# A change to a kernel

A Trainium2 kernel in raw Bass. Each change is traced through the code before it is run; then its result is given, and at the end why.

## The kernel

This version passes the check below. Parts that the changes do not touch are left out, as marked.

~~~python
from contextlib import ExitStack
import concourse.bass as bass
from concourse import mybir
P = 128
TILE = 128
# ... lines 6 to 11 stand in the diff
ACT = mybir.ActivationFunctionType
# ... lines 13 to 22 stand in the diff
    NG = attr.shape[0]
    CW = CHUNK * P
    RW = CHUNK * D
    BANK = 512
    COLS = NT * P + WINDOW
    GROUP_LANDED = 16 * TILES
    SHIFT = WINDOW.bit_length() - 1
# ... lines 30 to 35 stand in the diff
            return ctx.enter_context(nc.sbuf_tensor(name, shape, dt))
        def sem(name):
            return ctx.enter_context(nc.semaphore(name))
        tables = [nc.dram_tensor(f"table{k}", [NT * P, D], F32).ap() for k in range(3)]
# ... lines 40 to 69 stand in the diff
            at_[0] += n
            return arena[:, at_[0] - n:at_[0]]
        dst_i = scratch(NG * TILES).bitcast(I32)
        span = scratch(2 * NG)
        span_all = scratch(2 * NG)
        windows_i = scratch(NG).bitcast(I32)
        windows = scratch(NG)
        visits = scratch(NG)
        assert at_[0] <= COLS
        last, minus_first = span_all[:, 0:NG], span_all[:, NG:2 * NG]
        ident = sb("ident", [P, P])
        eps = sb("eps", [P, 1])
# ... lines 82 to 88 left out
        b2a_col = sb("b2a_col", [D, 1])
        w2b_b = sb("w2b_b", [D + 1, D])
# ... lines 91 to 96 stand in the diff
        plan_step = sem("plan_step")
        spans_reduced = sem("spans_reduced")
        plan_ready = sem("plan_ready")
# ... lines 100 to 105 stand in the diff
        hit_built = [sem(f"hit_built{k}") for k in range(3)]
        scattered = [sem(f"scattered{k}") for k in range(3)]
        summed = [sem(f"summed{k}") for k in range(3)]
        attr_loaded = [sem(f"attr_loaded{r}") for r in range(RING)]
        multiplied = sem("multiplied")
        msg_ready = sem("msg_ready")
        msg_used = sem("msg_used")
        sums_staged = [sem(f"sums_staged{k}") for k in range(2)]
        sums_turned = [sem(f"sums_turned{k}") for k in range(2)]
        sums_taken = [sem(f"sums_taken{k}") for k in range(2)]
# ... lines 116 to 131 left out
        def over_groups(eng, body):
            with eng.Fori(0, NG // RING) as n:
                for r in range(RING):
                    body(n * RING + r, n, r)
            for r in range(NG % RING):
                body(NG // RING * RING + r, NG // RING, r)
# ... lines 138 to 141 left out
        def group_plan(eng, g):
            first = eng.value_load(plan[0:1, bass.ds(g, 1), 0:1], min_val=0, max_val=n_nodes)
            count = eng.value_load(plan[0:1, bass.ds(g, 1), 1:2], min_val=1, max_val=n_nodes // WINDOW + 1)
# ... lines 145 to 150 stand in the diff
            return dram.rearrange("(c t p) d -> c p t d", p=P, t=CHUNK)[bass.ds(c, 1)]\
                .rearrange("c p t d -> (c p) t d")
        def rows_at(buffer, c):
            return buffer[:, bass.ds(c * CHUNK, CHUNK), :]
        def flat(buffer):
            return buffer[:].rearrange("p t d -> p (t d)")
        block = ctx.enter_context(nc.Block())
        @block.sync
# ... lines 159 to 165 stand in the diff
                (w_node[:], w1a[0:D, :]), (b1a_all[:], b1a.rearrange("(a d) -> a d", a=1).to_broadcast([P, D])),
                (w1b_b[0:D, :], w1b), (w1b_b[D:D + 1, :], b1b.rearrange("(a d) -> a d", a=1)),
# ... lines 168 to 170 left out
            ):
                sp.dma_start(here, there).then_inc(weights_loaded, 16)
            sp.wait_ge(norm_step[0], 6)
            sp.dma_start(tiled(tables[0]), rows[:]).then_inc(table_stored[0], 16)
# ... lines 175 to 180 stand in the diff
                             rows_at(table_rows.rearrange("p (t d) -> p t d", d=D), c))\
                    .then_inc(table_stored[2], 16)
            def load_attr(g, n, r):
                sp.wait_ge(multiplied, g + 1)
# ... lines 185 to 195 left out
            if REST:
                sp.dma_start(out[FULL * P:n_nodes, :], rows[0:REST, FULL, :]).then_inc(stored, 16)
            sp.wait_ge(stored, 16 * (whole + (FULL > whole * CHUNK) + (REST > 0)))
        @block.gpsimd
# ... lines 200 to 212 stand in the diff
                    pool.wait_ge(indices_staged[k], g + 1)
                    pool.nop(nofuse=True)
                    for j in range(TILES):
                        pool.indirect_dma_start(
# ... lines 217 to 223 stand in the diff
                act.wait_ge(norm_step[k], 5)
                nc.scalar.activation(col_b[:], col_a[:], ACT.Sqrt, bias=eps[:], scale=1.0 / D)\
# ... lines 226 to 232 stand in the diff
                    act.wait_ge(slot_free[k], g + 3)
                    act.nop(nofuse=True)
                    nc.scalar.copy(staged[:, r, :],
                                   flat(src_all)[:, bass.ds((g + RING) * TILES, TILES)])\
                        .then_inc(indices_staged[k], 1)
                    if k == 2:
                        act.wait_ge(msg_used, g + 1)
# ... lines 240 to 258 stand in the diff
            stage_sums(1)
            deviation(1)
            act.wait_ge(norm_step[1], 6)
            def stage_h(c, b):
                act.wait_ge(h_turned, c + 1)
                act.nop(nofuse=True)
                nc.scalar.copy(stage_r[:, b, :], flat(rows)[:, bass.ds(c * RW, RW)]).then_inc(h_staged, 1)
                act.wait_ge(h_turned, c + 3)
                act.wait_ge(projected, c + 1)
                nc.scalar.copy(h_t[:], psum[0:D, 0:CW]).then_inc(h_copied, 1)
# ... lines 269 to 275 stand in the diff
                nc.scalar.copy(stage_r[:, b, :], flat(rows)[:, bass.ds(c * RW, RW)]).then_inc(l_staged, 1)
                act.wait_ge(l_turned, c + 3)
                act.wait_ge(l_hidden, c + 1)
                nc.scalar.copy(h_t[:], bank(4, CW)[0:D, :]).then_inc(l_copied, 1)
# ... lines 280 to 285 left out
        def _(pe):
            def scatter(k, g, values, width):
                first, count, before = group_plan(pe, g)
                with pe.Fori(0, count) as v:
# ... lines 290 to 292 left out
                    for j in range(TILES):
                        mm = pe.matmul(bank(2, WINDOW)[0:width, :], values[:, j, 0:width], hit[:, j, :],
                                       start=(j == 0), stop=(j == TILES - 1))
                    mm.then_inc(scattered[k], 1)
            def by_banks(matmul):
                for a in range(0, CW, BANK):
# ... lines 299 to 312 stand in the diff
                    pe.wait_ge(sums_taken[k], c + 1)
                    pe.nop(nofuse=True)
                    for t in range(CHUNK):
                        mm = pe.transpose(bank(b)[:, t * D:(t + 1) * D], stage_t[:, b, t * P:(t + 1) * P],
# ... lines 317 to 322 left out
            def project(c, b):
# ... lines 324 to 326 left out
                for t in range(CHUNK):
                    mm = pe.transpose(psum[0:D, t * P:(t + 1) * P], stage_r[:, b, t * D:(t + 1) * D], ident[:])
# ... lines 329 to 332 left out
                for t in range(CHUNK):
                    mm = pe.matmul(bank(2 + b)[:, t * D:(t + 1) * D], h_t[:, t * P:(t + 1) * P], w_node[:],
# ... lines 335 to 340 stand in the diff
                pe.wait_ge(slot_free[2], g + 1)
                for j in range(TILES // 2):
                    mm = pe.matmul(bank(r % 2)[:, j * P:(j + 1) * P],
                                   attr_ring[:, r, j * TILE:(j + 1) * TILE], w_attr[:], start=True, stop=True)
                mm.then_inc(multiplied, 1)
# ... lines 346 to 352 stand in the diff
            def layer(c, b):
                pe.wait_ge(l_rows, c + 1)
# ... lines 355 to 384 left out
        def _(dve):
            def norm(k):
# ... lines 387 to 402 left out
                nc.vector.scalar_tensor_tensor(out=rows[:], in0=rows3, scalar=0.0, in1=spread(col_a),
                                               op0=ALU.max, op1=ALU.mult).then_inc(norm_step[k], 1)
            nc.vector.memset(w_attr[:], 0.0).then_inc(consts, 1)
# ... lines 406 to 454 stand in the diff
                        dve.wait_ge(multiplied, g + 1 + RING)
                        dve.wait_ge(gathered[2][r], GROUP_LANDED * (n + 1))
                        dve.wait_ge(msg_ready, g + 1)
# ... lines 458 to 485 stand in the diff
                    dve.nop(nofuse=True)
                    turned = bank(b, RW).rearrange("p (t d) -> p t d", d=D)
                    if k == 0:
                        nc.vector.tensor_copy(rows_at(rows, c), turned).then_inc(sums_taken[0], 1)
                    else:
                        nc.vector.tensor_tensor(rows_at(x_rows, c), rows_at(x_rows, c), turned, ALU.add)\
                            .then_inc(sums_taken[1], 1)
                over_chunks(dve, take)
            dve.wait_ge(sums_taken[1], NCH + 2)
# ... lines 495 to 500 stand in the diff
                nc.vector.tensor_tensor(rows_at(table_rows.rearrange("p (t d) -> p t d", d=D), c),
                                        bank(2 + b, RW).rearrange("p (t d) -> p t d", d=D),
# ... lines 503 to 525 left out
def kernel(x, src, dst, edge_attr_64, L1_gnn_u, L1_gnn_w1a, L1_gnn_b1a, L1_gnn_w1b, L1_gnn_b1b,
# ... lines 527 to 531 left out
    n_nodes, d = x.shape
# ... lines 533 to 535 left out
    n_pad = groups * TILE * TILES - n_edges
# ... lines 537 to 548 stand in the diff
    }
# ... lines 550 to 557 left out
~~~

## The check

Each version is built for the chip and then run in the instruction-level simulator with its race detector on. The run must end, and the outputs must be finite and agree with the reference within bounds. A version can fail by a data race, a semaphore race, a deadlock, NaN or inf, wrong values, a read of memory that it has not written, or a refusal by the build. The simulator fills memory that was never written with NaN and refuses most reads of bytes that still belong to an earlier tile.

## Change 1, to the kernel above

~~~diff
--- before.py
+++ after.py
@@ -6,6 +6,12 @@
 TILES = 8
 RING = 4
 WINDOW = 64
+SPAN = 7
+TPS = 18
+WIDE = 96
+GATHERED = 196
+LAG = 3
+BY_VECTOR = (3, 8, 13)
 CHUNK = 7
 EPS = 1e-5
 ALU = mybir.AluOpType
@@ -13,10 +19,11 @@
 F32 = mybir.dt.float32
 I32 = mybir.dt.int32
 I16 = mybir.dt.int16
+BF16 = mybir.dt.bfloat16
 U32 = mybir.dt.uint32
 AX = mybir.AxisListType
 RMAX = bass.bass_isa.ReduceOp.max
-def gnn_kernel(nc, x, src, dst, attr, w1a, b1a, w1b, b1b, w2a, b2a, w2b, b2b, out):
+def gnn_kernel(nc, x, src, dst, src_c, dst_c, attr, w1a, b1a, w1b, b1b, w2a, b2a, w2b, b2b, out):
     n_nodes, D = out.shape
     NT = x.shape[0] // P
     NCH = NT // CHUNK
@@ -30,6 +37,14 @@
     FULL = n_nodes // P
     REST = n_nodes - FULL * P
     assert NCH * CHUNK == NT and NCH % 2 == 0 and TILES * D <= BANK and RW <= BANK and CW <= 2 * BANK
+    NC = src_c.shape[1]
+    NS = NC // TPS
+    KEYS = SPAN * NT
+    HK = KEYS // 2
+    ACT_TILES = [t for t in range(TPS) if t not in BY_VECTOR]
+    assert NS * TPS == NC and NS % 2 == 0 and NS > 4 and GATHERED >= 2 * NS and GATHERED % RING == 0
+    assert GATHERED * TILES + NC == NG * TILES and HK * 2 == KEYS and HK <= BANK and TPS * SPAN <= P
+    assert RING == 4 and TPS % 2 == 0 and NS <= P
     assert n_nodes < NT * P and WINDOW == 1 << SHIFT and NG % RING and TILE == P
     with ExitStack() as ctx:
         def sb(name, shape, dt=F32):
@@ -40,30 +55,61 @@
         psum = ctx.enter_context(nc.psum_tensor("psum", [P, 8 * BANK], F32))
         def bank(b, width=BANK):
             return psum[:, b * BANK:b * BANK + width]
-        src_all = sb("src_all", [P, NG + RING, TILES], I32)
-        dst_rel = sb("dst_rel", [P, NG, TILES])
-        plan = sb("plan", [P, NG, 4], I32)
-        node_no = sb("node_no", [P, COLS], I16)
+        src_all = sb("src_all", [P, NG + RING, TILES], I16)
+        dst_rel = sb("dst_rel", [P, NG, TILES], I16)
+        plan = sb("plan", [P, NG, 3], I32)
+        number = sb("number", [P, KEYS], I16)
         staged = sb("staged", [P, RING, TILES], U32)
         ring = sb("ring", [P, RING, TILES, D])
-        attr_ring = sb("attr_ring", [P, RING, TILES // 2 * TILE])
+        rel_now = sb("rel_now", [P, TILES])
         hit = sb("hit", [P, TILES, WINDOW])
-        pre = sb("pre", [P, 2, TILES * D])
-        msg = sb("msg", [P, 2, TILES, D + 1])
         tick = sb("tick", [P, 1])
+        tick_i = sb("tick_i", [P, 1], I32)
+        keys = sb("keys", [P, NS + 1, 2, TPS])
+        keys_now = sb("keys_now", [P, 2, 2, TPS])
+        low_ring = sb("low_ring", [P, RING, P], BF16)
+        key_ring = sb("key_ring", [P, RING, KEYS], BF16)
+        slot_node = sb("slot_node", [P, NS])
+        plan_c = sb("plan_c", [P, NS], I32)
+        wide = sb("wide", [P, 1], I32)
+        parts = sb("parts", [P, D])
+        hit_c = sb("hit_c", [P, WIDE])
+        mask = sb("mask", [P, TPS])
+        part_no = sb("part_no", [P, 1])
+        ones = sb("ones", [P, P])
+        limits = sb("limits", [P, 2, 4])
+        col_min = sb("col_min", [P, TPS])
+        col_max = sb("col_max", [P, TPS])
         x_rows = sb("x_rows", [P, NT, D])
         rows = sb("rows", [P, NT, D])
         arena = sb("arena", [P, COLS])
+        thirds = sb("thirds", [P, NT, 3, D], BF16)
         col_a = sb("col_a", [P, NT])
         col_b = sb("col_b", [P, NT])
         stage_t = sb("stage_t", [D, 2, CW])
-        stage_r = sb("stage_r", [P, 2, RW])
-        h_t = sb("h_t", [D, CW])
         inv_count = stage_t[:, 0, :]
         mean_t = stage_t[:, 1, :]
-        hid_t = sb("hid_t", [D + 1, CW])
+        counts = [flat_[:].rearrange("p t d -> p (t d)").bitcast(BF16) for flat_ in (rows, x_rows)]
+        thirds_f = thirds[:].rearrange("p t a d -> p (t a d)").bitcast(F32)
+        used = [0]
+        def in_thirds(n, partitions=P):
+            used[0] += n
+            assert used[0] <= NT * 3 * D // 2
+            return thirds_f[0:partitions, used[0] - n:used[0]]
+        src_i = in_thirds(NG * TILES).bitcast(I32)
+        dst_t = in_thirds(NC)
+        src_t = in_thirds(NC).bitcast(I32)
+        first_t = in_thirds(NC)
+        used[0] = 0
+        attr_ring = in_thirds(RING * TILES // 2 * TILE).rearrange("p (r e) -> p r e", r=RING)
+        pre = in_thirds(2 * TILES * D).rearrange("p (b e) -> p b e", b=2)
+        msg = in_thirds(2 * TILES * (D + 1)).rearrange("p (b t d) -> p b t d", b=2, t=TILES)
+        stage_r = in_thirds(2 * RW).rearrange("p (b e) -> p b e", b=2)
+        h_t = in_thirds(CW, D)
+        hid_t = in_thirds(CW, D + 1)
         sums = arena[0:D + 1, :]
         work = arena[:, 0:NT * D]
+        LIMITS = 24 + -(-TPS // 4)
         table_rows = arena[:, NT * D:2 * NT * D]
         at_ = [NT * D]
         def scratch(n):
@@ -91,6 +137,7 @@
         dst_loaded = sem("dst_loaded")
         x_loaded = sem("x_loaded")
         src_loaded = sem("src_loaded")
+        src_narrowed = sem("src_narrowed")
         weights_loaded = sem("weights_loaded")
         pool_consts = sem("pool_consts")
         consts = sem("consts")
@@ -100,6 +147,25 @@
         norm_step = [sem(f"norm_step{k}") for k in range(2)]
         std_ready = [sem(f"std_ready{k}") for k in range(2)]
         table_stored = [sem(f"table_stored{k}") for k in range(3)]
+        plan_c_step = sem("plan_c_step")
+        tiles_turned = sem("tiles_turned")
+        firsts_spread = sem("firsts_spread")
+        limits_reduced = sem("limits_reduced")
+        src_c_loaded = sem("src_c_loaded")
+        dst_c_loaded = sem("dst_c_loaded")
+        x_again = sem("x_again")
+        late_consts = sem("late_consts")
+        split_step = [sem(f"split_step{k}") for k in range(2)]
+        sweep_done = [sem(f"sweep_done{k}") for k in range(3)]
+        rel_step = [sem(f"rel_step{k}") for k in range(3)]
+        keys_staged = [sem(f"keys_staged{k}") for k in range(2)]
+        marked = [sem(f"marked{k}") for k in range(2)]
+        counted = [sem(f"counted{k}") for k in range(2)]
+        copied_a = [sem(f"copied_a{k}") for k in range(2)]
+        copied_v = [sem(f"copied_v{k}") for k in range(2)]
+        applied = [sem(f"applied{k}") for k in range(2)]
+        parts_ready = [sem(f"parts_ready{k}") for k in range(2)]
+        placed = [sem(f"placed{k}") for k in range(2)]
         indices_staged = [sem(f"indices_staged{k}") for k in range(3)]
         gathered = [[sem(f"gathered{k}_{r}") for r in range(RING)] for k in range(3)]
         slot_free = [sem(f"slot_free{k}") for k in range(3)]
@@ -145,6 +211,36 @@
             before = eng.value_load(plan[0:1, bass.ds(g, 1), 2:3], min_val=0,
                                     max_val=NG * (n_nodes // WINDOW + 1))
             return first, count, before
+        def tile_copied(eng, k, s, t):
+            if t < 0:
+                s, t = s - 1, t + TPS
+            if t in BY_VECTOR:
+                eng.wait_ge(copied_v[k], s * len(BY_VECTOR) + BY_VECTOR.index(t) + 2)
+            else:
+                eng.wait_ge(copied_a[k], s * len(ACT_TILES) + ACT_TILES.index(t) + 2)
+        def sums_before(s):
+            return s * 3 - 2 if not isinstance(s, int) or s > 1 else s + 1
+        def tile_counts(t):
+            return psum[:, t % 2 * 2 * BANK:(t % 2 * 2 + 2) * BANK].rearrange("p (a e) -> p a e", a=2)[:, :, 0:HK]
+        def slot_counts(b, t):
+            return counts[b][:, t * KEYS:(t + 1) * KEYS].rearrange("p (a e) -> p a e", a=2)
+        def over_supertiles(eng, body):
+            for b in range(2):
+                body(b, b, 0)
+            with eng.Fori(1, NS // 2) as n:
+                for b in range(2):
+                    body(n * 2 + b, b, n)
+        def over_late_groups(eng, body):
+            with eng.Fori(NS // 2, GATHERED // RING) as n:
+                for r in range(RING):
+                    body(n * RING + r, n, r)
+            assert NS // 2 < GATHERED // RING
+        def either(eng, narrow, gather_all):
+            flag = eng.value_load(wide[0:1, 0:1], min_val=0, max_val=1)
+            with eng.If(flag == 0):
+                narrow()
+            with eng.Else():
+                gather_all()
         def tiled(dram):
             return dram.rearrange("(t p) d -> p t d", p=P)
         def chunk_of(dram, c):
@@ -159,7 +255,9 @@
         def _(sp):
             sp.dma_start(dst_i, dst).then_inc(dst_loaded, 16)
             sp.dma_start(x_rows[:], tiled(x)).then_inc(x_loaded, 16)
-            sp.dma_start(flat(src_all)[:, 0:NG * TILES], src).then_inc(src_loaded, 16)
+            sp.dma_start(dst_t.bitcast(I32), dst_c).then_inc(dst_c_loaded, 16)
+            sp.dma_start(src_t, src_c).then_inc(src_c_loaded, 16)
+            sp.dma_start(src_i, src).then_inc(src_loaded, 16)
             sp.wait_ge(consts, 1)
             for here, there in (
                 (w_attr[0:D, 0:D], w1a[D:2 * D, :]), (w_attr[D:2 * D, D:2 * D], w1a[D:2 * D, :]),
@@ -175,6 +273,8 @@
             with sp.Fori(0, NCH) as c:
                 sp.wait_ge(sums_taken[0], c + 3)
                 sp.dma_start(chunk_of(tables[1], c), rows_at(rows, c)).then_inc(table_stored[1], 16)
+            sp.wait_ge(sweep_done[1], 1)
+            sp.dma_start(x_rows[:], tiled(x)).then_inc(x_again, 16)
             with sp.Fori(0, NCH) as c:
                 sp.wait_ge(biased, c + 3)
                 sp.dma_start(chunk_of(tables[2], c),
@@ -200,13 +300,23 @@
         def _(pool):
             nc.gpsimd.memset(ident[:], 0.0).then_inc(pool_consts, 1)
             nc.gpsimd.memset(flat(src_all)[:, NG * TILES:], 0).then_inc(pool_consts, 1)
-            nc.gpsimd.iota(node_no[:], pattern=[[1, COLS]], base=0, channel_multiplier=0)\
-                .then_inc(pool_consts, 1)
-            pool.wait_ge(pool_consts, 3)
+            nc.gpsimd.memset(keys[:, NS], 0.0).then_inc(pool_consts, 1)
+            nc.gpsimd.memset(mask[:], 1.0).then_inc(pool_consts, 1)
+            nc.gpsimd.iota(number[:], pattern=[[1, KEYS]], base=0, channel_multiplier=0).then_inc(pool_consts, 1)
+            nc.gpsimd.iota(tick_i[:], pattern=[[0, 1]], base=0, channel_multiplier=1).then_inc(pool_consts, 1)
+            pool.wait_ge(pool_consts, 6)
+            nc.gpsimd.affine_select(out=mask[:], in_=mask[:], compare_op=ALU.is_ge, fill=0.0, base=0,
+                                    pattern=[[-SPAN, TPS]], channel_multiplier=1).then_inc(pool_consts, 1)
+            pool.wait_ge(pool_consts, 7)
+            nc.gpsimd.affine_select(out=mask[:], in_=mask[:], compare_op=ALU.is_ge, fill=0.0, base=SPAN - 1,
+                                    pattern=[[SPAN, TPS]], channel_multiplier=-1).then_inc(pool_consts, 1)
             nc.gpsimd.affine_select(out=ident[:], in_=ident[:], compare_op=ALU.not_equal, fill=1.0, base=0,
                                     pattern=[[-1, P]], channel_multiplier=1).then_inc(pool_consts, 1)
-            pool.wait_ge(plan_step, 4)
+            pool.wait_ge(plan_step, 3)
             nc.gpsimd.partition_all_reduce(span_all, span, P, RMAX).then_inc(spans_reduced, 1)
+            pool.wait_ge(plan_c_step, LIMITS)
+            nc.gpsimd.partition_all_reduce(limits[:, 1], limits[:, 0], P, RMAX).then_inc(limits_reduced, 1)
+            pool.wait_ge(plan_ready, 1)
             for k in range(3):
                 pool.wait_ge(table_stored[k], 16 if k == 0 else 16 * NCH)
                 def gather(g, n, r):
@@ -217,7 +327,14 @@
                             ring[:, r, j, :], None, tables[k],
                             bass.IndirectOffsetOnAxis(ap=staged[:, r, j:j + 1], axis=0),
                         ).then_inc(gathered[k][r], 16)
-                over_groups(pool, gather)
+                def gather_some():
+                    with pool.Fori(0, GATHERED // RING) as n:
+                        for r in range(RING):
+                            gather(n * RING + r, n, r)
+                if k < 2:
+                    either(pool, gather_some, lambda: over_groups(pool, gather))
+                else:
+                    over_groups(pool, gather)
         @block.scalar
         def _(act):
             def deviation(k):
@@ -226,7 +343,7 @@
                     .then_inc(std_ready[k], 1)
             def sweep(k):
                 if k:
-                    act.wait_ge(gathered[k - 1][(NG - 1) % RING], GROUP_LANDED * (NG // RING + 1))
+                    act.wait_ge(sweep_done[k - 1], 1)
                 nc.scalar.copy(staged[:].rearrange("p r t -> p (r t)"), flat(src_all)[:, 0:RING * TILES])\
                     .then_inc(indices_staged[k], RING)
                 def body(g, n, r):
@@ -240,19 +357,57 @@
                         nc.scalar.activation(
                             msg[:, r % 2, :, 0:D], pre[:, r % 2, :].rearrange("p (t d) -> p t d", d=D),
                             ACT.Relu).then_inc(msg_ready, 1)
-                over_groups(act, body)
+                def stage_indices(g, r):
+                    act.wait_ge(scattered[k], g + 1)
+                    act.nop(nofuse=True)
+                    nc.scalar.copy(staged[:, r, :],
+                                   flat(src_all)[:, bass.ds((g + RING) * TILES, TILES)])\
+                        .then_inc(indices_staged[k], 1)
+                def stage_keys(s, b):
+                    if not isinstance(s, int) or s > 1:
+                        act.wait_ge(marked[k], (s - 1) * (2 * TPS))
+                        act.nop(nofuse=True)
+                    nc.scalar.copy(keys_now[:, b].rearrange("p a t -> p (a t)"),
+                                   keys[:, bass.ds(s, 1)].rearrange("p s a t -> p (s a t)"))\
+                        .then_inc(keys_staged[k], 1)
+                def supertile(s, b, n):
+                    stage_keys(s + 1, 1 - b)
+                    for t in range(TPS):
+                        if t in ACT_TILES:
+                            if t == 0 and not (isinstance(s, int) and s < 2):
+                                act.wait_ge(applied[k], s - 1)
+                            act.wait_ge(counted[k], s * TPS + t + 1)
+                            nc.scalar.copy(slot_counts(b, t), tile_counts(t)).then_inc(copied_a[k], 1)
+                        if t == 2 and not (isinstance(s, int) and s == 0):
+                            stage_indices(s * 2 - 1, (2 * b - 1) % RING)
+                        if t == 12:
+                            stage_indices(s * 2, 2 * b)
+                def narrow():
+                    act.wait_ge(split_step[k], 7)
+                    act.wait_ge(table_stored[k], 16 if k == 0 else 16 * NCH)
+                    stage_keys(0, 0)
+                    over_supertiles(act, supertile)
+                    stage_indices(2 * NS - 1, RING - 1)
+                    over_late_groups(act, lambda g, n, r: stage_indices(g, r))
+                if k < 2:
+                    either(act, narrow, lambda: over_groups(act, body))
+                else:
+                    over_groups(act, body)
             def stage_sums(k):
-                act.wait_ge(slot_free[k], NG + 2)
+                act.wait_ge(sweep_done[k], 1)
                 def body(c, b):
                     act.wait_ge(sums_turned[k], c + 1)
                     act.nop(nofuse=True)
                     nc.scalar.activation(stage_t[:, b, :], sums[0:D, bass.ds(c * CW, CW)],
                                          ACT.Relu if k == 0 else ACT.Copy).then_inc(sums_staged[k], 1)
                 over_chunks(act, body)
-            act.wait_ge(consts, 3)
+            act.wait_ge(consts, 2)
             deviation(0)
             act.wait_ge(src_loaded, 16)
-            act.wait_ge(pool_consts, 4)
+            act.wait_ge(pool_consts, 9)
+            nc.scalar.copy(flat(src_all)[:, 0:NG * TILES], src_i).then_inc(src_narrowed, 1)
+            act.wait_ge(src_narrowed, 1)
+            act.wait_ge(plan_ready, 1)
             sweep(0)
             stage_sums(0)
             sweep(1)
@@ -269,7 +424,7 @@
             over_chunks(act, stage_h)
             act.sem_inc(msg_ready, 2)
             sweep(2)
-            act.wait_ge(msg_used, NG + 2)
+            act.wait_ge(sweep_done[2], 1)
             def layer(c, b):
                 act.wait_ge(l_turned, c + 1)
                 act.nop(nofuse=True)
@@ -299,14 +454,80 @@
                     mm = matmul(a, min(CW, a + BANK))
                 return mm
             pe.wait_ge(weights_loaded, 16 * 11)
-            pe.wait_ge(pool_consts, 4)
-            pe.wait_ge(consts, 3)
+            pe.wait_ge(pool_consts, 9)
+            pe.wait_ge(consts, 2)
+            pe.wait_ge(plan_c_step, 1)
+            for q in range(TPS):
+                mm = pe.transpose(psum[0:NS, q * P:(q + 1) * P], dst_t[:, q * NS:(q + 1) * NS], ident[:])
+            mm.then_inc(tiles_turned, 1)
+            pe.wait_ge(plan_c_step, 4)
+            for q in range(0, TPS, 4):
+                cols = min(4, TPS - q) * NS
+                mm = pe.matmul(bank(q // 4, cols), ones[0:NS, :], first_t[0:NS, q * NS:q * NS + cols],
+                               start=True, stop=True)
+            mm.then_inc(firsts_spread, 1)
             pe.wait_ge(plan_ready, 1)
             for k in range(2):
                 def sum_rows(g, n, r):
                     pe.wait_ge(gathered[k][r], GROUP_LANDED * (n + 1))
                     scatter(k, g, ring[:, r], D)
-                over_groups(pe, sum_rows)
+                def place_group(g, n, r, sums_done):
+                    pe.wait_ge(gathered[k][r], GROUP_LANDED * (n + 1))
+                    pe.wait_ge(hit_built[k], g + 1)
+                    pe.wait_ge(summed[k], sums_done)
+                    pe.nop(nofuse=True)
+                    for j in range(TILES):
+                        mm = pe.matmul(bank(6, WINDOW)[0:D, :], ring[:, r, j, :], hit[:, j, :],
+                                       start=(j == 0), stop=(j == TILES - 1))
+                    mm.then_inc(scattered[k], 1)
+                def place_supertile(s, sums_done):
+                    pe.wait_ge(parts_ready[k], s * 2 + 2)
+                    pe.wait_ge(summed[k], sums_done)
+                    pe.nop(nofuse=True)
+                    pe.matmul(bank(7, WIDE)[0:D, :], parts[:], hit_c[:], start=True, stop=True)\
+                        .then_inc(placed[k], 1)
+                def apply(s, b, a, z):
+                    if a == 0:
+                        tile_copied(pe, k, s, BY_VECTOR[-1])
+                        tile_copied(pe, k, s, TPS - 1)
+                        pe.nop(nofuse=True)
+                    weights = counts[b].rearrange("p (s h) -> p s h", h=NT)
+                    for c in range(a, z):
+                        mm = pe.matmul(bank(4 + b, 3 * D), weights[:, :, c],
+                                       thirds[:, c].rearrange("p a d -> p (a d)"),
+                                       start=(c == 0), stop=(c == NT - 1))
+                    if z == NT:
+                        mm.then_inc(applied[k], 1)
+                def supertile(s, b, n):
+                    static = isinstance(s, int)
+                    for t in range(TPS):
+                        pe.wait_ge(marked[k], s * (2 * TPS) + 2 * t + 2)
+                        if not static or s or t >= 2:
+                            tile_copied(pe, k, s, t - 2)
+                        pe.nop(nofuse=True)
+                        slot = (b * TPS + t) % RING
+                        for a in range(2):
+                            mm = pe.matmul(bank(t % 2 * 2 + a, HK), low_ring[:, slot, :],
+                                           key_ring[:, slot, a * HK:(a + 1) * HK], start=True, stop=True)
+                        mm.then_inc(counted[k], 1)
+                        if t >= 1 and not (static and s == 0):
+                            apply(s - 1, 1 - b, NT * (t - 1) // (TPS - 1), NT * t // (TPS - 1))
+                        if t == 3 and not (static and s < 2):
+                            place_supertile(s - 2, sums_before(s) - 1)
+                        if t == 8:
+                            place_group(s * 2, n, 2 * b, sums_before(s) + (0 if static and s == 0 else 1))
+                        if t == TPS - 1:
+                            place_group(s * 2 + 1, n, 2 * b + 1,
+                                        sums_before(s) + (1 if static and s == 0 else 2 if static else 3))
+                def narrow():
+                    pe.wait_ge(split_step[k], 7)
+                    over_supertiles(pe, supertile)
+                    total = sums_before(NS)
+                    apply(NS - 1, 1, 0, NT)
+                    place_supertile(NS - 2, total)
+                    place_supertile(NS - 1, total + 2)
+                    over_late_groups(pe, lambda g, n, r: place_group(g, n, r, g - 2 * NS + total + 3))
+                either(pe, narrow, lambda: over_groups(pe, sum_rows))
                 pe.sem_inc(sums_turned[k], 2)
                 def turn(c, b):
                     pe.wait_ge(sums_staged[k], c + 1)
@@ -335,6 +556,7 @@
                                    start=True, stop=True)
                 mm.then_inc(projected, 1)
             over_chunks(pe, project)
+            pe.wait_ge(late_consts, 1)
             pe.sem_inc(multiplied, RING)
             def messages(g, n, r):
                 pe.wait_ge(attr_loaded[r], 16 * (n + 1))
@@ -346,7 +568,7 @@
                 pe.wait_ge(msg_ready, g + 3)
                 scatter(2, g, msg[:, r % 2], D + 1)
             over_groups(pe, messages)
-            pe.wait_ge(msg_used, NG + 2)
+            pe.wait_ge(sweep_done[2], 1)
             pe.sem_inc(l_turned, 2)
             pe.sem_inc(l_hidden, 1)
             pe.sem_inc(l_out, 1)
@@ -406,49 +628,146 @@
             nc.vector.memset(eps[:], EPS)
             nc.vector.memset(count_all[0:D, :], 0.0)
             nc.vector.memset(count_all[D:D + 1, :], 1.0)
-            nc.vector.memset(hid_t[D:D + 1, :], 1.0)
             nc.vector.memset(tick[:], 0.0)
-            nc.vector.memset(msg[:, :, :, D:D + 1], 1.0).then_inc(consts, 1)
-            dst_f = flat(dst_rel)
-            dve.wait_ge(dst_loaded, 16)
-            nc.vector.tensor_copy(dst_f, dst_i).then_inc(plan_step, 1)
-            dve.wait_ge(plan_step, 1)
-            nc.vector.tensor_reduce(span[:, 0:NG], dst_rel[:], AX.X, ALU.max).then_inc(plan_step, 1)
-            nc.vector.tensor_reduce(windows, dst_rel[:], AX.X, ALU.min).then_inc(plan_step, 1)
-            dve.wait_ge(plan_step, 3)
-            nc.vector.tensor_scalar(span[:, NG:2 * NG], windows, -1.0, None, ALU.mult).then_inc(plan_step, 1)
-            dve.wait_ge(plan_step, 4)
-            nc.vector.tensor_scalar(eps[:], eps[:], 1.0, None, ALU.mult).then_inc(consts, 1)
+            nc.vector.memset(limits[:, 0], 0.0)
+            nc.vector.memset(ones[:], 1.0).then_inc(consts, 1)
             dve.wait_ge(x_loaded, 16)
             norm(0)
+            dst_3 = dst_i.rearrange("p (g t) -> p g t", t=TILES)
+            dve.wait_ge(dst_loaded, 16)
+            nc.vector.tensor_reduce(span[:, 0:NG], dst_3, AX.X, ALU.max).then_inc(plan_step, 1)
+            nc.vector.tensor_reduce(windows, dst_3, AX.X, ALU.min).then_inc(plan_step, 1)
+            dve.wait_ge(plan_step, 2)
+            nc.vector.tensor_scalar(span[:, NG:2 * NG], windows, -1.0, None, ALU.mult).then_inc(plan_step, 1)
+            dve.wait_ge(dst_c_loaded, 16)
+            nc.vector.tensor_copy(dst_t, dst_t.bitcast(I32)).then_inc(plan_c_step, 1)
+            dve.wait_ge(tiles_turned, 1)
+            turned = psum[0:NS, 0:TPS * P].rearrange("p (q e) -> p q e", e=P)
+            nc.vector.tensor_reduce(col_min[0:NS, :], turned, AX.X, ALU.min).then_inc(plan_c_step, 1)
+            nc.vector.tensor_reduce(col_max[0:NS, :], turned, AX.X, ALU.max).then_inc(plan_c_step, 1)
+            dve.wait_ge(plan_c_step, 3)
+            nc.vector.tensor_tensor(first_t[0:NS, :].rearrange("p (q m) -> p q m", q=TPS),
+                                    ident[0:NS, 0:NS].unsqueeze(1).to_broadcast([NS, TPS, NS]),
+                                    col_min[0:NS, :].unsqueeze(2).to_broadcast([NS, TPS, NS]), ALU.mult)\
+                .then_inc(plan_c_step, 1)
+            nc.vector.tensor_tensor(col_max[0:NS, :], col_max[0:NS, :], col_min[0:NS, :], ALU.subtract)\
+                .then_inc(plan_c_step, 1)
+            dve.wait_ge(plan_c_step, 5)
+            nc.vector.tensor_reduce(limits[0:NS, 0, 0:1], col_max[0:NS, :], AX.X, ALU.max).then_inc(plan_c_step, 1)
+            dve.wait_ge(pool_consts, 9)
+            nc.vector.tensor_tensor(col_b[:, 0:TPS], mask[:], number[:, 0:TPS], ALU.mult).then_inc(plan_c_step, 1)
+            dve.wait_ge(plan_c_step, 7)
+            nc.vector.tensor_reduce(part_no[:], col_b[:, 0:TPS], AX.X, ALU.add).then_inc(plan_c_step, 1)
+            dve.wait_ge(plan_c_step, 8)
+            nc.vector.tensor_scalar(part_no[:], part_no[:], -float(SPAN), None, ALU.mult).then_inc(plan_c_step, 1)
+            dve.wait_ge(plan_c_step, 9)
+            nc.vector.tensor_tensor(part_no[:], part_no[:], tick_i[:], ALU.add).then_inc(plan_c_step, 1)
+            dve.wait_ge(firsts_spread, 1)
+            dve.wait_ge(plan_c_step, 10)
+            for q in range(0, TPS, 4):
+                cols = min(4, TPS - q) * NS
+                nc.vector.tensor_copy(first_t[:, q * NS:q * NS + cols], bank(q // 4, cols))\
+                    .then_inc(plan_c_step, 1)
+            at = 10 + -(-TPS // 4)
+            dve.wait_ge(plan_c_step, at)
+            nc.vector.tensor_tensor(dst_t, dst_t, first_t, ALU.subtract).then_inc(plan_c_step, 1)
+            dve.wait_ge(src_c_loaded, 16)
+            keys_low, keys_high = keys[:, 0:NS, 0, :], keys[:, 0:NS, 1, :]
+            nc.vector.tensor_scalar(work[:, 0:NC].bitcast(I32), src_t, P - 1, None, ALU.bitwise_and)\
+                .then_inc(plan_c_step, 1)
+            nc.vector.tensor_scalar(src_t, src_t, P.bit_length() - 1, None, ALU.logical_shift_right)\
+                .then_inc(plan_c_step, 1)
+            dve.wait_ge(plan_c_step, at + 3)
+            nc.vector.tensor_copy(keys_low, work[:, 0:NC].bitcast(I32).rearrange("p (s t) -> p s t", t=TPS))\
+                .then_inc(plan_c_step, 1)
+            nc.vector.scalar_tensor_tensor(out=keys_high, in0=dst_t.rearrange("p (s t) -> p s t", t=TPS),
+                                           scalar=float(NT), in1=src_t.rearrange("p (s t) -> p s t", t=TPS),
+                                           op0=ALU.mult, op1=ALU.add).then_inc(plan_c_step, 1)
+            firsts = first_t.rearrange("p (s t) -> p s t", t=TPS)
+            nc.vector.tensor_tensor(work[:, NC:2 * NC].rearrange("p (s t) -> p s t", t=TPS), firsts,
+                                    mask[:].unsqueeze(1).to_broadcast([P, NS, TPS]), ALU.mult)\
+                .then_inc(plan_c_step, 1)
+            nc.vector.tensor_copy(plan_c[0:1, :], firsts[0:1, :, 0]).then_inc(plan_c_step, 1)
+            dve.wait_ge(plan_c_step, at + 7)
+            nc.vector.tensor_reduce(slot_node[:], work[:, NC:2 * NC].rearrange("p (s t) -> p s t", t=TPS),
+                                    AX.X, ALU.add).then_inc(plan_c_step, 1)
+            dve.wait_ge(plan_c_step, at + 8)
+            nc.vector.tensor_tensor(slot_node[:], slot_node[:], firsts[:, :, 0], ALU.subtract)\
+                .then_inc(plan_c_step, 1)
+            dve.wait_ge(plan_c_step, at + 9)
+            nc.vector.tensor_scalar(slot_node[:], slot_node[:], part_no[:, 0:1], None, ALU.add)\
+                .then_inc(plan_c_step, 1)
+            dve.wait_ge(plan_c_step, at + 10)
+            slots = TPS * SPAN
+            nc.vector.tensor_reduce(limits[0:slots, 0, 1:2], slot_node[0:slots, :], AX.X, ALU.max)\
+                .then_inc(plan_c_step, 1)
+            nc.vector.tensor_reduce(limits[0:slots, 0, 2:3], slot_node[0:slots, :], AX.X, ALU.min)\
+                .then_inc(plan_c_step, 1)
+            dve.wait_ge(plan_c_step, at + 12)
+            nc.vector.tensor_scalar(limits[0:slots, 0, 2:3], limits[0:slots, 0, 2:3], -1.0, None, ALU.mult)\
+                .then_inc(plan_c_step, 1)
             dve.wait_ge(spans_reduced, 1)
-            nc.vector.tensor_tensor(dst_rel[:], dst_rel[:], minus_first.unsqueeze(2).to_broadcast([P, NG, TILES]),
+            nc.vector.tensor_tensor(dst_rel[:], dst_3, minus_first.unsqueeze(2).to_broadcast([P, NG, TILES]),
                                     ALU.add).then_inc(plan_step, 1)
             nc.vector.tensor_tensor(windows_i, last, minus_first, ALU.add).then_inc(plan_step, 1)
-            dve.wait_ge(plan_step, 6)
+            dve.wait_ge(plan_step, 5)
             nc.vector.tensor_scalar(windows_i, windows_i, SHIFT, None, ALU.logical_shift_right)\
                 .then_inc(plan_step, 1)
+            dve.wait_ge(plan_step, 6)
+            nc.vector.tensor_scalar(windows, windows_i, 1.0, None, ALU.add).then_inc(plan_step, 1)
             dve.wait_ge(plan_step, 7)
-            nc.vector.tensor_scalar(windows, windows_i, 1.0, None, ALU.add).then_inc(plan_step, 1)
+            nc.vector.tensor_reduce(limits[:, 0, 3:4], windows[:, 0:GATHERED], AX.X, ALU.max)\
+                .then_inc(plan_c_step, 1)
+            nc.vector.memset(span[:, 0:NG], 1.0).then_inc(plan_step, 1)
             dve.wait_ge(plan_step, 8)
-            nc.vector.memset(span[:, 0:NG], 1.0).then_inc(plan_step, 1)
-            dve.wait_ge(plan_step, 9)
             nc.vector.tensor_tensor_scan(visits, span[:, 0:NG], windows, 0.0, ALU.mult, ALU.add)\
                 .then_inc(plan_step, 1)
-            dve.wait_ge(plan_step, 10)
+            dve.wait_ge(plan_step, 9)
             nc.vector.tensor_tensor(plan[0:1, :, 2], visits[0:1, :], windows[0:1, :], ALU.subtract)
             nc.vector.tensor_copy(plan[0:1, :, 1], windows[0:1, :])
             nc.vector.tensor_scalar(plan[0:1, :, 0], minus_first[0:1, :], -1.0, None, ALU.mult)\
                 .then_inc(plan_step, 1)
-            dve.wait_ge(plan_step, 11)
-            dve.wait_ge(pool_consts, 4)
+            dve.wait_ge(limits_reduced, 1)
+            for i, most in enumerate((SPAN - 1, WIDE - 1, 0, 1)):
+                nc.vector.tensor_scalar(limits[:, 0, i:i + 1], limits[:, 1, i:i + 1], float(most), None,
+                                        ALU.is_gt).then_inc(plan_step, 1)
+            dve.wait_ge(plan_step, 14)
+            nc.vector.tensor_reduce(wide[:], limits[:, 0, :], AX.X, ALU.max).then_inc(plan_step, 1)
+            dve.wait_ge(plan_step, 15)
+            dve.wait_ge(pool_consts, 9)
             nc.vector.tensor_copy(tick[:], tick[:]).then_inc(plan_ready, 1)
+            def split(k):
+                rest = work.rearrange("p (t d) -> p t d", d=D)
+                step = split_step[k]
+                dve.wait_ge(src_narrowed, 1)
+                nc.vector.tensor_copy(thirds[:, :, 0, :], rows[:]).then_inc(step, 1)
+                dve.wait_ge(step, 1)
+                nc.vector.tensor_tensor(rest, rows[:], thirds[:, :, 0, :], ALU.subtract).then_inc(step, 1)
+                dve.wait_ge(step, 2)
+                nc.vector.tensor_copy(thirds[:, :, 1, :], rest).then_inc(step, 1)
+                dve.wait_ge(step, 3)
+                nc.vector.tensor_tensor(rest, rest, thirds[:, :, 1, :], ALU.subtract).then_inc(step, 1)
+                dve.wait_ge(step, 4)
+                nc.vector.tensor_copy(thirds[:, :, 2, :], rest).then_inc(step, 1)
+                dve.wait_ge(step, 5)
+                dve.wait_ge(table_stored[k], 16 if k == 0 else 16 * NCH)
+                for b in range(2):
+                    nc.vector.memset(counts[b][:, TPS * KEYS:P * NT], 0.0).then_inc(step, 1)
             def sweep(k):
                 width = D if k < 2 else D + 1
                 nc.vector.memset(arena[:], 0.0).then_inc(summed[k], 1)
                 dve.sem_inc(slot_free[k], 2)
+                dve.sem_inc(rel_step[k], 1)
                 if k == 2:
                     dve.sem_inc(msg_used, 2)
+                def window_at(begin, size):
+                    begin = nc.s_assert_within(begin, 0, COLS - size,
+                                               skip_runtime_bounds_check_because="spans end within the nodes")
+                    return sums[0:width, bass.ds(begin, size)]
+                def mark_hits(rel):
+                    nc.vector.tensor_tensor(
+                        hit[:], number[:, 0:WINDOW].unsqueeze(1).to_broadcast([P, TILES, WINDOW]),
+                        rel.unsqueeze(2).to_broadcast([P, TILES, WINDOW]), ALU.is_equal).then_inc(hit_built[k], 1)
                 def body(g, n, r):
                     first, count, before = group_plan(dve, g)
                     if k == 2:
@@ -458,28 +777,109 @@
                         nc.vector.tensor_tensor(pre[:, r % 2, :], bank(r % 2),
                                                 ring[:, r].rearrange("p t d -> p (t d)"), ALU.add)\
                             .then_inc(slot_free[2], 1)
+                    dve.wait_ge(rel_step[k], before + g + 1)
+                    dve.nop(nofuse=True)
+                    nc.vector.tensor_copy(rel_now[:], dst_rel[:, bass.ds(g, 1), :].rearrange("p g t -> p (g t)"))\
+                        .then_inc(rel_step[k], 1)
                     with dve.Fori(0, count) as v:
-                        nc.vector.tensor_tensor(
-                            hit[:],
-                            node_no[:, bass.ds(v * WINDOW, WINDOW)].unsqueeze(1)
-                            .to_broadcast([P, TILES, WINDOW]),
-                            dst_rel[:, bass.ds(g, 1), :].rearrange("p g t -> p (g t)").unsqueeze(2)
-                            .to_broadcast([P, TILES, WINDOW]),
-                            ALU.is_equal).then_inc(hit_built[k], 1)
-                        begin = nc.s_assert_within(first + v * WINDOW, 0, COLS - WINDOW,
-                                                   skip_runtime_bounds_check_because="the span is within the nodes")
-                        window = sums[0:width, bass.ds(begin, WINDOW)]
+                        dve.wait_ge(rel_step[k], before + g + v + 2)
+                        mark_hits(rel_now[:])
+                        dve.wait_ge(hit_built[k], before + v + 1)
+                        nc.vector.tensor_scalar(rel_now[:], rel_now[:], -float(WINDOW), None, ALU.add)\
+                            .then_inc(rel_step[k], 1)
+                        window = window_at(first + v * WINDOW, WINDOW)
                         dve.wait_ge(scattered[k], before + v + 1)
                         dve.wait_ge(summed[k], before + v + 1)
                         dve.nop(nofuse=True)
                         nc.vector.tensor_tensor(window, window, bank(2, WINDOW)[0:width, :], ALU.add)\
                             .then_inc(summed[k], 1)
                     nc.vector.tensor_copy(tick[:], tick[:]).then_inc(slot_free[k] if k < 2 else msg_used, 1)
-                over_groups(dve, body)
+                def mark_group(g):
+                    mark_hits(dst_rel[:, bass.ds(g, 1), :].rearrange("p g t -> p (g t)"))
+                def sum_group(g, sums_done):
+                    first = dve.value_load(plan[0:1, bass.ds(g, 1), 0:1], min_val=0, max_val=n_nodes)
+                    window = window_at(first, WINDOW)
+                    dve.wait_ge(scattered[k], g + 1)
+                    dve.wait_ge(summed[k], sums_done)
+                    dve.nop(nofuse=True)
+                    nc.vector.tensor_tensor(window, window, bank(6, WINDOW)[0:D, :], ALU.add)\
+                        .then_inc(summed[k], 1)
+                def add_parts(s, b):
+                    dve.wait_ge(applied[k], s + 1)
+                    dve.nop(nofuse=True)
+                    nc.vector.tensor_reduce(parts[:], bank(4 + b, 3 * D).rearrange("p (a d) -> p d a", a=3),
+                                            AX.X, ALU.add).then_inc(parts_ready[k], 1)
+                    nc.vector.tensor_scalar(hit_c[:], number[:, 0:WIDE], slot_node[:, bass.ds(s, 1)], None,
+                                            ALU.is_equal).then_inc(parts_ready[k], 1)
+                def sum_supertile(s, sums_done):
+                    first = dve.value_load(plan_c[0:1, bass.ds(s, 1)], min_val=0, max_val=n_nodes)
+                    window = window_at(first, WIDE)
+                    dve.wait_ge(placed[k], s + 1)
+                    dve.wait_ge(summed[k], sums_done)
+                    dve.nop(nofuse=True)
+                    nc.vector.tensor_tensor(window, window, bank(7, WIDE)[0:D, :], ALU.add)\
+                        .then_inc(summed[k], 1)
+                def supertile(s, b, n):
+                    static = isinstance(s, int)
+                    dve.wait_ge(keys_staged[k], s + 1)
+                    done = sums_before(s)
+                    for t in range(TPS):
+                        slot = (b * TPS + t) % RING
+                        if not static or s or t >= RING:
+                            dve.wait_ge(counted[k], s * TPS + (t - RING + 1))
+                        nc.vector.tensor_scalar(low_ring[:, slot, :], number[:, 0:P], keys_now[:, b, 0, t:t + 1],
+                                                None, ALU.is_equal).then_inc(marked[k], 1)
+                        nc.vector.tensor_scalar(key_ring[:, slot, :], number[:], keys_now[:, b, 1, t:t + 1],
+                                                None, ALU.is_equal).then_inc(marked[k], 1)
+                        u = t - LAG
+                        if u in BY_VECTOR:
+                            if u == BY_VECTOR[0] and not (static and s < 2):
+                                dve.wait_ge(applied[k], s - 1)
+                            dve.wait_ge(counted[k], s * TPS + u + 1)
+                            nc.vector.tensor_copy(slot_counts(b, u), tile_counts(u)).then_inc(copied_v[k], 1)
+                        if t == 1 and not (static and s < 2):
+                            add_parts(s - 2, b)
+                        if t == 2 and not (static and s == 0):
+                            sum_group(s * 2 - 1, done)
+                            done = done + 1
+                        if t == 4:
+                            mark_group(s * 2)
+                        if t == 7 and not (static and s < 2):
+                            sum_supertile(s - 2, done)
+                            done = done + 1
+                        if t == 11:
+                            sum_group(s * 2, done)
+                            done = done + 1
+                        if t == 13:
+                            mark_group(s * 2 + 1)
+                def late_group(g, n, r):
+                    mark_group(g)
+                    sum_group(g, g - 2 * NS + sums_before(NS) + 3)
+                def narrow():
+                    dve.sem_inc(copied_a[k], 1)
+                    dve.sem_inc(copied_v[k], 1)
+                    over_supertiles(dve, supertile)
+                    total = sums_before(NS)
+                    sum_group(2 * NS - 1, total)
+                    add_parts(NS - 2, 0)
+                    sum_supertile(NS - 2, total + 1)
+                    add_parts(NS - 1, 1)
+                    sum_supertile(NS - 1, total + 2)
+                    over_late_groups(dve, late_group)
+                if k < 2:
+                    either(dve, narrow, lambda: over_groups(dve, body))
+                else:
+                    over_groups(dve, body)
+                nc.vector.tensor_copy(tick[:], tick[:]).then_inc(sweep_done[k], 1)
             for k in range(2):
                 if k:
                     dve.wait_ge(sums_staged[0], NCH)
+                    dve.wait_ge(sums_taken[0], NCH + 2)
+                split(k)
+                dve.wait_ge(split_step[k], 7)
                 sweep(k)
+                if k:
+                    dve.wait_ge(x_again, 16)
                 dve.sem_inc(sums_taken[k], 2)
                 def take(c, b):
                     dve.wait_ge(sums_turned[k], c + 3)
@@ -495,6 +895,8 @@
             dve.wait_ge(table_stored[1], 16 * NCH)
             norm(1)
             dve.sem_inc(biased, 2)
+            nc.vector.memset(hid_t[D:D + 1, :], 1.0)
+            nc.vector.memset(msg[:, :, :, D:D + 1], 1.0).then_inc(late_consts, 1)
             def bias(c, b):
                 dve.wait_ge(projected, c + 2)
                 dve.nop(nofuse=True)
@@ -537,12 +939,17 @@
     def by_partition(index, fill):
         a = _np.concatenate([_np.asarray(index), _np.full(n_pad, fill, _np.asarray(index).dtype)])
         return _np.ascontiguousarray(a.reshape(groups, TILE, TILES).transpose(1, 0, 2).reshape(TILE, -1))
+    def by_tile(index, fill):
+        a = _np.concatenate([_np.asarray(index), _np.full(n_pad, fill, _np.asarray(index).dtype)])
+        return _np.ascontiguousarray(a.reshape(-1, TILE)[GATHERED * TILES:].T)
     attr = _np.concatenate([_np.asarray(edge_attr_64), _np.zeros((n_pad, d), _np.float32)])
     attr = attr.reshape(groups, TILE, TILES // 2, 2, d).transpose(0, 3, 4, 2, 1)
     arrays = {
         "x": _np.concatenate([_np.asarray(x), _np.zeros((node_rows - n_nodes, d), _np.float32)]),
         "src": by_partition(src, 0),
         "dst": by_partition(dst, n_nodes),
+        "src_c": by_tile(src, 0),
+        "dst_c": by_tile(dst, n_nodes),
         "attr": _np.ascontiguousarray(attr.reshape(groups, 2 * d, TILES // 2 * TILE)),
         "w1a": L1_gnn_w1a, "b1a": L1_gnn_b1a, "w1b": L1_gnn_w1b, "b1b": L1_gnn_b1b,
         "w2a": L1_gnn_w2a, "b2a": L1_gnn_b2a, "w2b": L1_gnn_w2b, "b2b": L1_gnn_b2b,
~~~

### Trace

1. The hunks, in order.
- New constants `SPAN`, `TPS`, `WIDE`, `GATHERED`, `LAG`, `BY_VECTOR`; new inputs `src_c`, `dst_c`; new asserts.
- Buffers: `src_all` and `dst_rel` become I16, `number` replaces `node_no`. `src_i`, `dst_t`, `src_t`, `first_t` alias `thirds`, and so do `attr_ring`, `pre`, `msg`, `stage_r`, `h_t`, `hid_t`. `counts[0]` aliases `rows`, `counts[1]` aliases `x_rows`. `LIMITS = 24 + 5 = 29`.
- New semaphores and loop helpers, with `either` branching on `wide`.
- SP: three index loads, and `x` reloaded after `sweep_done[1]`.
- Pool: more constants, a second `partition_all_reduce`, `gather_some`.
- ACT: `narrow`, the copy of `src_i` into `src_all`, `sweep_done` waits.
- PE: planning transposes and matmuls; counts in banks 0 to 3, `apply` in 4 and 5, groups in 6, supertiles in 7.
- DVE: planning on `plan_c_step`, `split`, `narrow`, `rel_now`, late memsets.
- Host: `by_tile`.

2. `pool_consts`: three memsets before (`ident`, `src_all` tail, `keys`), then `mask`, two iotas make 6, three `affine_select` make 9. The waits for 9 match. `consts`: the `w_attr` memset and the `ones` memset make 2, as ACT and PE wait.

3. Is `LIMITS` reached? With `at = 15`: increments up to `part_no += tick_i` give 10, five bank copies give 15. Then `dst_t` 16, and 17, shift 18, `keys_low` 19, `keys_high` 20, product 21, `plan_c` 22, reduce 23, subtract 24, add 25, two reduces 27, negate 28, `limits[:, 0, 3:4]` 29. Pool's wait for 29 is met by the last writer of `limits[:, 0]`. `plan_step`: 3 for Pool, 5 after `windows_i`, 9 after the scan, 10 after `plan`, 14 after four compares, 15 after `wide`. All waits match.

4. The four compares rewrite `limits[:, 0]`, which Pool read; `dve.wait_ge(limits_reduced, 1)` stands before them. Partitions 126 and 127 of columns 1 and 2 hold the memset's 0.

5. `split(0)` writes `thirds` over the planning aliases. ACT's read of `src_i` is covered by `dve.wait_ge(src_narrowed, 1)`; PE's reads of `dst_t` and `first_t` by `tiles_turned` and `firsts_spread`; DVE's own by the `plan_c_step` waits. The memset of the `counts[0]` tail overwrites `rows`, after `table_stored[k]` and step 5. The `counts[1]` tail overwrites `x_rows`, whose reader is inside `norm(0)`, left out; `x_again` restores it before `take` for k = 1.

6. Order of sums in `narrow`. `summed` starts at 1 from the memset. DVE: s = 0 `sum_group(0)` gives 2; s = 1 groups 1, 2 give 4; s = 2 group 3 gives 5, supertile 0 gives 6, group 4 gives 7. `sums_before` gives 1, 2, 4, 7, agreeing. PE `place_group(1)` waits 2 (bank 6 read by group 0 done), group 2 waits 3, group 3 waits 4, group 4 waits 5, group 5 waits 7; `place_supertile(1)` waits 6. In the tail, supertile NS−1 waits `total + 2`, which is supertile NS−2's sum, and late group 2·NS waits `total + 3`. Banks 6 and 7 are ordered.

7. Is `hit` overwritten early? `mark_group(s*2)` at t = 4 follows `sum_group(s*2-1)`, which waited `scattered >= s*2`. `mark_group(s*2+1)` follows `sum_group(s*2)` likewise. The loop index `n` in `place_group` is s // 2 = g // 4, giving `GROUP_LANDED * (n + 1)` correctly.

8. Rings and count banks. DVE tile t waits `counted >= s*18 + t - 3`, the tile four back in the same slot; 36 tiles per pair keep `slot` continuous. PE tile t waits `tile_copied(t - 2)`, the last reader of the same bank pair; the `+ 2` allows for DVE's starting `sem_inc`. Copies into `counts[b]` wait `applied >= s - 1`. `apply(s, a=0)` waits tiles 13 and 17 of s, the last copy of each engine.

9. Banks 4 and 5: `apply(s-1)` starts at t = 1 of s into the bank `add_parts(s-3)` read at t = 1 of s−1; PE waited `parts_ready` for it in `place_supertile(s-3)`. In the tail `apply(NS-1)` targets bank 5, last read by `add_parts(NS-3)`, waited at s = NS−1. Ordered.

10. `parts` and `hit_c` in the tail: `add_parts(NS-2)` overwrites what `place_supertile(NS-3)` read; `sum_supertile(NS-3)` waited `placed >= NS-2` earlier on DVE. Closed by that wait.

11. `stage_keys(s+1)` waits `marked >= s*36`, the end of supertile s−1, which read that half of `keys_now`. The last call reads `keys[:, NS]`, zeroed by Pool. `stage_indices(g)` waits `scattered >= g + 1`, so the ring slot and its index slot are free before gather g+4.

12. The stationary operand of `apply`: `weights = counts[b].rearrange("p (s h) -> p s h", h=NT)`. `counts[b]` has NT·D·2 bf16 elements, so s = 2D; `TILES * D <= BANK` and `w_attr` of 2D columns give D = 64 and s = 128. The column step is NT elements, inside the step range the Trainium skill, TensorE: Matmul & The Clock Gate, gives for fast weight load. Slots 126 and 127 are the zeroed tail. Both operands are bf16.

13. `over_late_groups` loops from `NS // 2` to `GATHERED // RING`; group 4·(NS/2) = 2·NS is the first late group, matching the tail counts.

14. Same-engine neighbours on DVE without a wait. The Trainium skill, VectorE: DVE Perf Modes, states that a read directly after a write on that engine needs a semaphore. `nc.vector.tensor_scalar(src_t, src_t, ..., logical_shift_right)` overwrites `src_t` straight after the `bitwise_and` reads it: a write after read. `col_max - col_min` follows waits at 3. In `sweep`, `memset(arena)` follows `split_step >= 7`, which covers the reads of `rest`. The final `tick` copy reads `tick` written by an earlier copy, with waits and ops between in `narrow`; for k = 2 it follows the last body's `tick` copy directly, reading and writing the same word, with no wait. The body's copy increments `msg_used`, which DVE does not wait on before this one. Whether that in-place pair on one engine is flagged, the Trainium skill does not say; the value is 0 either way.

15. Operand types. `tensor_tensor(part_no, part_no, tick_i)` mixes F32 and I32, `tensor_reduce` reads I32, `wide` is written I32; DVE converts to fp32 internally and indices stay below 2^24. Bitwise ops run on I32 in and out. `is_equal` writes exact 0 or 1 in bf16; counts up to 128 are exact in bf16; three bf16 thirds rebuild fp32.

16. Late aliases. `msg` and `hid_t` memsets come after `sweep(1)`, whose last sum waited `placed`, hence after the last `apply` read `thirds`. `attr_ring` loads wait `multiplied`, raised by PE after `late_consts`. ACT's Relu into `msg` writes columns 0:D only. `stage_r` is written after `norm_step[1] >= 6`. Space cannot be totalled, since NT and NG are not printed; `in_thirds` is guarded by its assert.

17. Bank handover: ACT's last count copy precedes `sweep_done` use by `stage_sums`, and PE `turn` waits `sums_staged`, so banks 0 and 1 are free.

18. Weighing. Every count traced agrees. The possible faults are the unwaited `tick` pair of step 14 and SBUF space. The riskiest new access is the copy of counts over `rows`, closed by `act.wait_ge(table_stored[k], ...)`, `split_step >= 7` and `applied >= s - 1`. The forecast is a pass, with a data race as the main alternative.

Verdict before the run: it passes the check (chance of passing: 57 in 100).

### Result

The version failed with a data race.

~~~text
RaceCondition: Single-core race (core 0)
READ(tick) without proper synchronization with prior op WRITE(tick) which is DVE instruction #11061, but this READ is only synchronized with DVE instructions through #11058.
Prior Instruction I-9837 : DVE TensorCopy out=[dt.float32@tick_set:[[1, 128], [1, 1]]] in=[dt.float32@tick_set:[[1, 128], [1, 1]]]  update:S[msg_used]++1
Current Instruction I-9838 : DVE TensorCopy out=[dt.float32@tick_set:[[1, 128], [1, 1]]] in=[dt.float32@tick_set:[[1, 128], [1, 1]]]  update:S[sweep_done2]++1
~~~

## Trying a fix

Step 14 found it: I-9837, the last body's `tick` copy raising `msg_used`, is DVE #11061; I-9838, raising `sweep_done2`, is synchronized only through #11058. The full-gather branch for k below 2 has the same slip with `slot_free[k]`. Both need a wait for `NG + 2`.

~~~diff
--- before.py
+++ after.py
@@ -867,8 +867,11 @@
                     sum_supertile(NS - 1, total + 2)
                     over_late_groups(dve, late_group)
+                def all_groups():
+                    over_groups(dve, body)
+                    dve.wait_ge(slot_free[k] if k < 2 else msg_used, NG + 2)
                 if k < 2:
-                    either(dve, narrow, lambda: over_groups(dve, body))
+                    either(dve, narrow, all_groups)
                 else:
-                    over_groups(dve, body)
+                    all_groups()
                 nc.vector.tensor_copy(tick[:], tick[:]).then_inc(sweep_done[k], 1)
             for k in range(2):
~~~

Each semaphore starts the sweep with 2 and gains one per group, so `NG + 2` is reached exactly when the last body's `tick` copy is complete. The narrow branch gets no such wait, because it adds nothing to `slot_free[k]` beyond 2. No space or other count changes. The remaining risk is a fault in the final layer, where stage buffers now lie in `thirds`, or wrong values hidden by the race; a pass is the likelier outcome. Chance of passing: 82 in 100.

The patched version passed the check.

The run confirms that the wait for `NG + 2` ends the reported race and that no other fault of the check shows; the patched version was not run on a chip. The wait orders the last body's copy before the closing one, so it removes the reported race. The `k < 2` wait stands only in the full-gather branch; if `narrow` was taken, as is likely because the first report names `sweep_done2` and not `sweep_done0`, no run tested it.

## Why change 1 failed

The deciding rule is in the Trainium skill, VectorE: DVE Perf Modes: the DRAIN does not make a same-engine read after write safe. Before the change no `sweep_done` copy followed, and the body's copies were a group apart, likely ordered by the `scattered[k]` wait through left-out PE waits.

On a chip the read could be stale, but `tick` holds 0.0 before and after and the printed code uses it for nothing else, so only the checker objects (not run).

The trace in hindsight. Step 14 found the pair: "it follows the last body's `tick` copy directly, reading and writing the same word, with no wait". It then left open whether the pair is flagged, and added that "the value is 0 either way".

The step had opened by citing the rule that a read directly after a write on DVE needs a semaphore, and this pair is that case. It weighed the unchanged value as an excuse, although the check lists a data race as a failure apart from wrong values.

The printed `else: over_groups(dve, body)` makes the pair adjacent on every run for k = 2. Step 18 should have ranked it as certain, not "possible".

The counts of steps 2, 3, 6 and 11 hold on recount. Step 16 names the wrong wait: the last sum of `narrow` is a late group's, which waited `scattered`, not `placed`; its conclusion stands, since the supertile sums before it waited `placed`. The second suspicion, SBUF space, was not a fault: the patched version leaves every buffer as it was, and it builds.

To carry over. When a change adds a DVE instruction, even a dummy that only carries a `then_inc`, check whether it reads a word that an earlier DVE instruction wrote, on each branch and after the last loop trip. If no wait or explicit drain between the two is ordered after that write, it is a race for the check, even when the value never changes.
